# A change to a kernel

A Trainium2 kernel in Tile for eight cores. Each change is traced through the code before it is run; then its result is given, and at the end why.

## The inputs

From the reference program:

~~~python
kernel_name = 'mk_conv_preact_d1_conv_nchw768_r2_e411df'
_drawn_inputs = setup_float32
def setup_float32(seed: int=0):
    np.random.seed(seed)
    _w = jnp.asarray
    def _rec_inputs():
        import jax
        import jax.numpy as jnp
        _gk = jax.random.key(0)
        x = -0.0002221 + 1 * jax.random.normal(jax.random.fold_in(_gk, 1), (32, 384, 32, 32), jnp.float32)
        return x
    x = _rec_inputs()
    def _L0_conv_setup():
        import jax, jax.numpy as jnp
        import numpy as np
        DIM = 384
        HEADS = 12
        B, C, H, W = (32, DIM, 32, 32)
        key = jax.random.key(0)
        k1, k2, k3, k4 = jax.random.split(key, 4)
        x = jax.random.normal(k1, (B, C, H, W), dtype=jnp.float32)
        scale = 1.0 / np.sqrt(DIM)
        qkv_w = jax.random.normal(k2, (DIM, DIM), dtype=jnp.float32) * scale
        temp = jnp.ones((HEADS, 1), dtype=jnp.float32)
        out_w = jax.random.normal(k3, (DIM, DIM), dtype=jnp.float32) * scale
        out_b = jax.random.normal(k4, (DIM,), dtype=jnp.float32) * 0.01
        return {'x': x, 'qkv_w': qkv_w, 'temp': temp, 'out_w': out_w, 'out_b': out_b}
    _L0_conv_all = _L0_conv_setup()
    _L0_conv_in = {k: v for k, v in _L0_conv_all.items() if k in ('qkv_w', 'temp', 'out_w', 'out_b')}
    del _L0_conv_all
    return {'x': x, 'L0_conv_qkv_w': _L0_conv_in['qkv_w'], 'L0_conv_temp': _L0_conv_in['temp'], 'L0_conv_out_w': _L0_conv_in['out_w'], 'L0_conv_out_b': _L0_conv_in['out_b']}
def setup_float32(seed=0):
    import zlib
    import numpy as np
    out = dict(_drawn_inputs(seed))
    spreads = {'L0_conv_temp': (1.0, 0.6)}
    factors = {'L0_conv_out_b': 6.263}
    for name, (base, spread) in spreads.items():
        noise = np.random.default_rng([zlib.crc32(name.encode()), seed]).standard_normal(out[name].shape)
        drawn = base * np.exp(spread * noise) if base else spread * noise
        out[name] = jnp.asarray(drawn.astype(out[name].dtype))
    for name, factor in factors.items():
        out[name] = (out[name] * factor).astype(out[name].dtype)
    return out
def setup_inputs():
    return {k: jnp.asarray(v).astype(jnp.bfloat16) for k, v in setup_float32(0).items()}
~~~

## The kernel

This version passes the check below.

~~~python
from contextlib import ExitStack
from concourse import mybir
from concourse.libnrt import PhysicalAddress, get_dma_mask_from_physical, logical_to_physical_core_id
BF = mybir.dt.bfloat16
F32 = mybir.dt.float32
I32 = mybir.dt.int32
ET = mybir.EngineType
ALU = mybir.AluOpType
ACTF = mybir.ActivationFunctionType
AX = mybir.AxisListType
NB = 4
NLAND = 2
NWARM = 11
NPRE = 2
PIECES = [[[(0, 1), (1, 3)], [(0, 2), (2, 3)]]] * 2 + [[[(0, 3)], [(0, 2), (2, 3)]]] * (NB - 3) + [[[(0, 3)], [(0, 3)]]]
SEM = {}
FREE = 0
def pieces(b, u, s):
    return [(0, 1), (1, 2), (2, 3)] if (b, u, s) == (0, 0, 0) else PIECES[b][u]
def sender(b, s, u, k0):
    return min(s, 1) if (u, k0) == (1, 2) else s
for _b in range(NB):
    for _s in range(7):
        for _u in range(2):
            for _k, _ in pieces(_b, _u, _s):
                if sender(_b, _s, _u, _k) < _s:
                    SEM[_b, _s, _u, _k] = SEM[_b, 1, _u, _k]
                elif (_b - NLAND, _s, _u, _k) in SEM:
                    SEM[_b, _s, _u, _k] = SEM[_b - NLAND, _s, _u, _k]
                else:
                    SEM[_b, _s, _u, _k] = FREE
                    FREE += 1
def input_shard_spec():
    return {"x": (("core_a", "core_b", "hbm"), None, None, None)}
def _route(src, dst, node):
    return PhysicalAddress.from_phys(dst, node_id=node), get_dma_mask_from_physical(src, dst)
def kernel(tc, ins, outs):
    nc = tc.nc
    V, A, T, P = nc.vector, nc.scalar, nc.tensor, nc.gpsimd
    out = outs[0]
    o4 = out.rearrange("b (p k) (u v) w -> b u p k (v w)", k=3, u=2)
    x = ins["x"].rearrange("b (p k) h w -> b p k (h w)", k=3)
    with ExitStack() as es:
        cp = es.enter_context(tc.sbuf_pool(name="const", bufs=1))
        sb = es.enter_context(tc.sbuf_pool(name="sb", bufs=2))
        s1 = es.enter_context(tc.sbuf_pool(name="s1", bufs=1))
        ps = es.enter_context(tc.psum_pool(name="ps", bufs=1))
        def big(tag="e"):
            return ps.tile([128, 512], F32, tag=tag, name=tag, bufs=3)
        def small(shape, dt):
            return ps.tile(shape, dt, tag="sm", name="sm", bufs=2)
        xt = [cp.tile([128, 3, 1024], BF, name=f"x{b}") for b in range(NB)]
        land = [[cp.tile([128, 2, 1536], BF, name=f"land{r}_{s}") for s in range(7)] for r in range(NLAND)]
        qn = cp.tile([128, 3, 384], BF, name="qn")
        on = cp.tile([128, 3, 384], BF, name="on")
        tb = cp.tile([128, 12], BF, name="tb")
        bb = cp.tile([128, 3], BF, name="bb")
        for k in range(3):
            for u in range(2):
                nc.sync.dma_start(out=xt[0][:, k, u * 512:u * 512 + 512], in_=x[0, :, k, u * 512:u * 512 + 512])
        nc.sync.dma_start(out=qn[:], in_=ins["L0_conv_qkv_w"].rearrange("(j p) c -> p j c", p=128))
        nc.sync.dma_start(out=on[:], in_=ins["L0_conv_out_w"].rearrange("(p k) c -> p k c", k=3))
        nc.sync.dma_start(out=tb[:], in_=ins["L0_conv_temp"].rearrange("h o -> (h o)").partition_broadcast(128))
        nc.sync.dma_start(out=bb[:], in_=ins["L0_conv_out_b"].rearrange("(p k) -> p k", k=3))
        for b in range(1, NB):
            nc.sync.dma_start(out=xt[b][:], in_=x[b])
        ident = cp.tile([128, 128], BF, name="ident")
        G = cp.tile([128, 128], F32, name="G")
        Gd = cp.tile([128, 128], F32, name="Gd")
        Ga = cp.tile([128, 128], F32, name="Ga")
        msk = cp.tile([128, 3, 12], F32, name="msk")
        msk2 = cp.tile([128, 2, 12], F32, name="msk2")
        E = cp.tile([128, 384], BF, name="E")
        ones = cp.tile([128, 128], BF, name="ones")
        wrm = cp.tile([128, 512], BF, name="wrm")
        eps5 = cp.tile([128, 2], F32, name="eps5")
        eps8 = cp.tile([128, 24], F32, name="eps8")
        zero = cp.tile([1, 128], BF, name="zero")
        mhalf = cp.tile([128, 1], F32, name="mhalf")
        scr = cp.tile([128, 1], F32, name="scr")
        piTs = [cp.tile([128, 1024], BF, name=f"piT{i}") for i in range(2)]
        V.memset(wrm[:].bitcast(F32), 0.5)
        V.memset(scr[:], 1.0)
        V.memset(eps5[:, 0:1], 0.0)
        V.memset(eps5[:, 1:2], 1e-5)
        V.memset(eps8[:], 1e-8)
        V.memset(mhalf[:], -0.5)
        V.memset(ones[:], 1.0)
        V.memset(zero[:], 0.0)
        for t in piTs:
            V.memset(t[:].bitcast(F32), 0.0)
        ND = 2176.0 / 3072.0
        def band(t, pattern, mult, width):
            P.affine_select(out=t, in_=t, compare_op=ALU.is_ge, fill=0.0, base=0, pattern=pattern, channel_multiplier=mult)
            P.affine_select(out=t, in_=t, compare_op=ALU.is_ge, fill=0.0, base=width - 1,
                            pattern=[[-s, n] for s, n in pattern], channel_multiplier=-mult)
        P.memset(ident[:], 1.0)
        band(ident[:], [[-1, 128]], 1, 1)
        P.memset(G[:], 0.25)
        band(G[:].rearrange("p (g f) -> p g f", f=4), [[-4, 32], [0, 4]], 1, 4)
        P.tensor_scalar(out=Gd[:], in0=G[:], scalar1=ND, scalar2=None, op0=ALU.mult)
        P.tensor_scalar(out=Ga[:], in0=G[:], scalar1=1.0 / 3072.0, scalar2=None, op0=ALU.mult)
        P.memset(msk[:], 1.0)
        band(msk[:], [[128, 3], [-32, 12]], 1, 32)
        def late_consts():
            P.memset(msk2[:], 1.0)
            band(msk2[:].rearrange("p a (j h) -> p (a j) h", h=4), [[0, 6], [-32, 4]], 1, 32)
            P.memset(E[:], 1.0)
            band(E[:], [[1, 384]], -32, 32)
        bias = cp.tile([128, 3], F32, name="bias")
        maskt = cp.tile([128, 3, 12], F32, name="maskt")
        w1T = cp.tile([128, 3, 384], BF, name="w1T")
        w2T = cp.tile([128, 3, 3, 128], BF, name="w2T")
        cc = es.enter_context(tc.collective(replica_groups=[list(range(8))],
                                            shared_outs=[t[:] for lr in land for t in lr],
                                            sems=FREE + NB - NLAND))
        def warm(n, rhs=None):
            if n:
                pd = big()
                for _ in range(n):
                    T.matmul(pd[:], lhsT=wrm[:, :128], rhs=wrm[:] if rhs is None else rhs, start=True, stop=True)
        def bn(b, st, pieces, lo, hi):
            for n in range(lo, hi):
                k, a, e = pieces[n]
                V.bn_stats(out=st[:, n], in_=xt[b][:, k, a:e])
        FULL = [(k, u * 512, u * 512 + 512) for k in range(3) for u in range(2)]
        PART = [(0, 0, 512), (1, 0, 512), (1, 512, 640), (2, 0, 512), (2, 512, 1024)]
        def fold(b, st, pg):
            mv = sb.tile([128, 2], F32, name="mv")
            nm = sb.tile([128, 1], F32, name="nm")
            ve = sb.tile([128, 1], F32, name="ve")
            rs = sb.tile([128, 1], F32, name="rs")
            mh = sb.tile([128, 2], BF, name="mh")
            gs = sb.tile([128, 2], F32, name="gs")
            wp = sb.tile([128, 3, 384], BF, name="wp")
            def aggr():
                V.bn_aggr(out=mv[:], in_=st[:, 0:6 if b else 5])
            def ex2():
                V.scalar_tensor_tensor(out=mv[:, 1:2], in0=mv[:, 0:1], scalar=mv[:, 0:1], in1=mv[:, 1:2],
                                       op0=ALU.mult, op1=ALU.add)
            def group():
                if b:
                    T.matmul(pg[:], lhsT=G[:], rhs=eps5[:], start=True, stop=False)
                T.matmul(pg[:], lhsT=(G if b else Gd)[:], rhs=mv[:], start=False, stop=True)
            def evac():
                V.tensor_scalar(out=nm[:], in0=pg[:, 0:1], scalar1=pg[:, 0:1], scalar2=-1.0, op0=ALU.mult, op1=ALU.mult)
            def msq():
                V.tensor_copy(gs[:], pg[:])
            def var():
                V.tensor_scalar(out=ve[:], in0=nm[:], scalar1=(gs if b == 1 else pg)[:, 1:2], scalar2=1e-5, op0=ALU.add, op1=ALU.max)
                P.tensor_tensor(out=rs[:], in0=ve[:], in1=mhalf[:], op=ALU.pow)
            def mhi():
                V.tensor_copy(mh[:, 0:1], gs[:, 0:1])
            def mlo():
                V.tensor_tensor(out=mh[:, 1:2], in0=gs[:, 0:1], in1=mh[:, 0:1], op=ALU.subtract)
            def scale():
                for k in range(3):
                    (P if b == 1 else V).tensor_scalar(out=wp[:, k], in0=w1T[:, k], scalar1=rs[:], scalar2=None, op0=ALU.mult)
            return (wp, mh), [aggr, ex2, group, evac, msq, var, mhi, mlo, scale]
        def stats0():
            xb = xt[0]
            pg = small([128, 2], F32)
            late_consts()
            st = sb.tile([128, 6, 6], F32, name="st")
            sa = sb.tile([128, 2, 2], F32, name="sa")
            ja = s1.tile([128, 512], BF, name="ja")
            for n, (k, a, e) in enumerate([(0, 512, 1024), (1, 640, 1024)]):
                A.activation(out=ja[:, :e - a], in_=xb[:, k, a:e], func=ACTF.Identity, accum_out=sa[:, n, 0:1])
                A.activation(out=ja[:, :e - a], in_=xb[:, k, a:e], func=ACTF.Square, accum_out=sa[:, n, 1:2])
            T.matmul(pg[:], lhsT=G[:], rhs=eps5[:], start=True, stop=False)
            for n in range(2):
                T.matmul(pg[:], lhsT=Ga[:], rhs=sa[:, n], start=False, stop=False)
            def w1tr(k):
                pt = big("em"[k % 2])[:].bitcast(BF)
                for j in range(3):
                    T.transpose(pt[:, j * 128:(j + 1) * 128], qn[:, j, k:384:3], ident[:])
                A.copy(w1T[:, k], pt[:, :384])
            w1tr(0)
            bn(0, st, PART, 0, 5)
            res, steps = fold(0, st, pg)
            for f in steps[:3]:
                f()
            w1tr(1)
            w1tr(2)
            for f in steps[3:7]:
                f()
            V.tensor_copy(bias[:], bb[:])
            V.tensor_copy(maskt[:, 0], tb[:])
            steps[7]()
            for j in (2, 1, 0):
                V.tensor_tensor(out=maskt[:, j], in0=msk[:, j], in1=maskt[:, 0], op=ALU.mult)
            steps[8]()
            for j in range(3):
                pt = big("em"[j % 2])[:].bitcast(BF)
                for k in range(3):
                    T.transpose(pt[:, k * 128:(k + 1) * 128], on[:, k, j * 128:(j + 1) * 128], ident[:])
                A.mul(w2T[:, j].rearrange("p k m -> p (k m)"), pt[:, :384], -1.0)
            warm(NPRE)
            return res
        def sample(b, wp, mh, fill, more):
            xb = xt[b]
            if more:
                st1 = sb.tile([128, 6, 6], F32, name="st")
            nbn = iter(range(6))
            def stat(n=1):
                for _ in range(n if more else 0):
                    i = next(nbn)
                    bn(b + 1, st1, FULL, i, i + 1)
            w = sb.tile([128, 3, 1024], BF, name="w")
            wq = sb.tile([128, 3, 1024], BF, name="wq")
            wqT = sb.tile([128, 3, 8, 128], BF, name="wqT")
            nrm = sb.tile([128, 3, 2], F32, name="nrm")
            inv = sb.tile([128, 3], F32, name="inv")
            Bm = sb.tile([128, 3, 12], BF, name="Bm")
            nb = sb.tile([128, 3], F32, name="nb")
            pws, pts = {}, {}
            half = [slice(0, 512), slice(512, 1024)]
            def mm(j, u, ks=(0, 1, 2)):
                if 0 in ks:
                    pws[j, u] = big("em"[u])
                pw = pws[j, u]
                for k in ks:
                    T.matmul(pw[:], lhsT=wp[:, k, j * 128:(j + 1) * 128], rhs=xb[:, k, half[u]], start=(k == 0), stop=(k == 2))
            def sq(j, u):
                A.activation(out=wq[:, j, half[u]], in_=pws[j, u][:], func=ACTF.Square, bias=nb[:, j:j + 1],
                             accum_out=nrm[:, j, u:u + 1])
            def cpw(j, u, eng):
                if eng is not A:
                    eng.tensor_scalar(out=w[:, j, half[u]], in0=pws[j, u][:], scalar1=nb[:, j:j + 1], scalar2=None, op0=ALU.add)
                else:
                    A.activation(out=w[:, j, half[u]], in_=pws[j, u][:], func=ACTF.Identity, bias=nb[:, j:j + 1])
            def nadd(js):
                V.tensor_tensor(out=inv[:, js], in0=nrm[:, js, 0], in1=nrm[:, js, 1], op=ALU.add)
            def nmax(js):
                V.tensor_scalar(out=inv[:, js], in0=inv[:, js], scalar1=1e-24, scalar2=None, op0=ALU.max)
            def nboth(j):
                V.tensor_scalar(out=inv[:, j:j + 1], in0=nrm[:, j, 0:1], scalar1=nrm[:, j, 1:2], scalar2=1e-24,
                                op0=ALU.add, op1=ALU.max)
            def nrec(js):
                V.reciprocal(inv[:, js], inv[:, js])
            def nmask(js):
                n = js.stop - js.start
                V.tensor_tensor(out=Bm[:, js], in0=maskt[:, js], in1=inv[:, js].unsqueeze(2).to_broadcast([128, n, 12]),
                                op=ALU.mult)
            def tr(j):
                pt = pts[j] = big("eme"[j])[:].bitcast(BF)
                for t in range(8):
                    T.transpose(pt[:, t * 128:(t + 1) * 128], wq[:, j, t * 128:(t + 1) * 128], ident[:])
            def trc(j, eng, lo=0, hi=1024):
                o = wqT[:, j].rearrange("p t m -> p (t m)")[:, lo:hi]
                if eng is A:
                    A.copy(o, pts[j][:, lo:hi])
                else:
                    V.tensor_copy(o, pts[j][:, lo:hi])
            mm(0, 0, (0, 1))
            pb = small([128, 3, 2], F32)
            for j in range(3):
                for k in range(3):
                    T.matmul(pb[:, j], lhsT=wp[:, k, j * 128:(j + 1) * 128], rhs=mh[:], start=(k == 0), stop=(k == 2))
            mm(0, 0, (2,))
            V.tensor_reduce(out=nb[:], in_=pb[:], axis=AX.X, op=ALU.add, negate=True)
            for j, u in ((0, 1), (1, 0), (1, 1), (2, 0), (2, 1)):
                mm(j, u)
            for j in range(3):
                for u in range(2):
                    sq(j, u)
            js01, js2 = slice(0, 2), slice(2, 3)
            pss = small([128, 8, 12], F32)
            res = steps = None
            def step(i):
                if more:
                    steps[i]()
            if b:
                stat(2)
                cpw(0, 0, V)
                stat()
                cpw(0, 1, V)
                cpw(1, 0, V)
            else:
                res, steps = fold(1, st1, small([128, 2], F32))
                stat(4)
                cpw(0, 0, V)
                stat()
            nadd(js01)
            nmax(js01)
            nrec(js01)
            nmask(js01)
            if b == 0:
                stat()
            nboth(2)
            if b == 0:
                step(0)
            nrec(js2)
            nmask(js2)
            tr(0)
            if b:
                cpw(1, 1, A)
            else:
                step(1)
                cpw(0, 1, A)
                cpw(1, 0, A)
            cpw(2, 0, A)
            T.matmul(pss[:].rearrange("p t h -> p (t h)"), lhsT=zero[:], rhs=zero[:, :96], start=True, stop=False)
            for j in range(3):
                for t in range(8):
                    T.matmul(pss[:, t], lhsT=wq[:, j, t * 128:(t + 1) * 128], rhs=Bm[:, j], start=False,
                             stop=(j == 2 and t == 7))
            tr(1)
            if b == 0:
                step(2)
            tr(2)
            if b:
                trc(0, V)
            if b == 1:
                warm(2)
            mx = sb.tile([128, 8], F32, name="mx")
            V.tensor_reduce(out=mx[:], in_=pss[:], axis=AX.X, op=ALU.max)
            sc = sb.tile([128, 8, 12], F32, name="sc")
            V.tensor_tensor(out=sc[:], in0=pss[:], in1=mx[:].unsqueeze(2).to_broadcast([128, 8, 12]), op=ALU.subtract)
            A.activation(out=sc[:], in_=sc[:], func=ACTF.Exp)
            if b:
                stat()
            trc(1, A)
            if b:
                trc(2, A)
            else:
                trc(2, A, 0, 512)
            fill(False)
            cpw(2, 1, A)
            if b == 0:
                cpw(1, 1, A)
            fill(True)
            pd = small([128, 2, 12], F32)
            T.matmul(pd[:].rearrange("p a h -> p (a h)"), lhsT=G[:], rhs=eps8[:], start=True, stop=False)
            se = sb.tile([128, 8], F32, name="se")
            V.tensor_reduce(out=se[:], in_=sc[:], axis=AX.X, op=ALU.add)
            if b == 0:
                step(3)
            V.reciprocal(se[:], se[:])
            if b == 0:
                step(4)
            pi = sb.tile([128, 8, 12], BF, name="pi")
            V.tensor_tensor(out=pi[:], in0=sc[:], in1=se[:].unsqueeze(2).to_broadcast([128, 8, 12]), op=ALU.mult)
            piT = piTs[b % 2]
            ptp = small([12, 1024], BF)
            for t in range(8):
                T.transpose(ptp[:, t * 128:(t + 1) * 128], pi[:, t], ident[:])
            if b:
                stat()
            else:
                step(5)
                trc(0, V)
                trc(2, V, 512, 1024)
            V.tensor_copy(piT[0:12, :512], ptp[:, :512])
            if b:
                A.copy(piT[0:12, 512:], ptp[:, 512:])
                stat()
            else:
                V.tensor_copy(piT[0:12, 512:], ptp[:, 512:])
            y = sb.tile([128, 3, 1024], BF, name="y")
            ot = sb.tile([128, 2, 3, 512], BF, name="ot")
            pps, pos, pbs = {}, {}, {}
            pooled = more
            def expand(u, j):
                pps[u, j] = big()
                T.matmul(pps[u, j][:], lhsT=E[:, j * 128:(j + 1) * 128], rhs=piT[:, half[u]], start=True, stop=True)
            def resid(u, k):
                pos[u, k] = big("m")
                if u == 0 or not pooled:
                    T.matmul(pos[u, k][:], lhsT=ident[:], rhs=xb[:, k, half[u]], start=True, stop=False)
            def pe(u, j):
                pbs[u, j] = sb.tile([128, 512], BF, tag="pb", name="pb", bufs=4)
                if b:
                    A.mul(pbs[u, j][:], pps[u, j][:], na[:, j:j + 1])
                else:
                    A.copy(pbs[u, j][:], pps[u, j][:])
            def ym(u, j):
                V.tensor_tensor(out=y[:, j, half[u]], in0=w[:, j, half[u]], in1=pbs[u, j][:], op=ALU.mult)
            def yd(u, j):
                V.scalar_tensor_tensor(out=y[:, j, half[u]], in0=pps[u, j][:], scalar=na[:, j:j + 1], in1=w[:, j, half[u]],
                                       op0=ALU.mult, op1=ALU.mult)
            def mm2(u, k, js):
                if u == 1:
                    resid(1, k)
                for j in js:
                    T.matmul(pos[u, k][:], lhsT=ow[:, j, k], rhs=y[:, j, half[u]],
                             start=(pooled and u == 1 and j == js[0]), stop=(j == js[-1]))
            def ev(u, k):
                if u == 1 and pooled:
                    tmp = sb.tile([128, 512], BF, tag="tmp", name="tmp", bufs=3)
                    A.activation(out=tmp[:], in_=pos[u, k][:], func=ACTF.Identity, bias=bias[:, k:k + 1])
                    P.tensor_tensor(out=ot[:, u, k], in0=tmp[:], in1=xb[:, k, half[u]], op=ALU.add)
                else:
                    A.activation(out=ot[:, u, k], in_=pos[u, k][:], func=ACTF.Identity, bias=bias[:, k:k + 1])
            for t in range(8):
                T.matmul(pd[:], lhsT=ones[:], rhs=pi[:, t].unsqueeze(1).to_broadcast([128, 2, 12]), start=False, stop=False)
            for j in (0, 1, 2) if b else (1, 0, 2):
                for t in range(8):
                    T.matmul(pd[:, 0, 4 * j:4 * j + 4], lhsT=wqT[:, j, t], rhs=pi[:, t, 4 * j:4 * j + 4],
                             start=False, stop=(j == 2 and t == 7))
            for j in range(3):
                expand(0, j)
            if b:
                for k in range(3):
                    resid(0, k)
            else:
                for j in range(3):
                    pe(0, j)
                for k in range(2):
                    resid(0, k)
                    expand(1, k)
            dm = sb.tile([128, 2, 3, 4], F32, name="dm")
            ds = sb.tile([128, 2, 3], F32, name="ds")
            na = sb.tile([128, 3], F32, name="na")
            if b and more:
                res, steps = fold(b + 1, st1, small([128, 2], F32))
            V.tensor_tensor(out=dm[:].rearrange("p a j h -> p a (j h)"), in0=pd[:], in1=msk2[:], op=ALU.mult)
            if b:
                step(0)
            V.tensor_reduce(out=ds[:], in_=dm[:], axis=AX.X, op=ALU.add)
            if b:
                step(1)
            V.reciprocal(na[:], ds[:, 0])
            V.tensor_tensor(out=na[:], in0=ds[:, 1], in1=na[:], op=ALU.mult)
            if b == 0:
                ow = s1.tile([128, 3, 3, 128], BF, name="ow")
                def fw(j, ks, eng):
                    if eng is A:
                        A.mul(ow[:, j, ks], w2T[:, j, ks], na[:, j:j + 1])
                    else:
                        V.tensor_scalar(out=ow[:, j, ks], in0=w2T[:, j, ks], scalar1=na[:, j:j + 1], scalar2=None, op0=ALU.mult)
                k0, k12 = slice(0, 1), slice(1, 3)
                js = (0, 1, 2)
                fw(0, k0, V)
                fw(1, k0, V)
                ym(0, 0)
                ym(0, 1)
                fw(2, k0, A)
                ym(0, 2)
                for j in js:
                    T.matmul(pos[0, 0][:], lhsT=ow[:, j, 0], rhs=y[:, j, half[0]], start=False, stop=(j == 2))
                expand(1, 2)
                fw(2, k12, A)
                fw(0, k12, V)
                fw(1, k12, V)
                pe(1, 0)
                V.tensor_tensor(out=y[:, 2, half[1]], in0=pps[1, 2][:], in1=w[:, 2, half[1]], op=ALU.mult)
                step(6)
                ev(0, 0)
                mm2(0, 1, js)
                pe(1, 1)
                ym(1, 0)
                step(7)
                ym(1, 1)
                step(8)
                ev(0, 1)
                resid(0, 2)
                mm2(0, 2, js)
                ev(0, 2)
            else:
                ow = w2T
                js = (1, 0, 2)
                yd(0, 1)
                for j in (0, 2):
                    pe(0, j)
                step(2)
                step(3)
                ym(0, 0)
                step(4)
                ym(0, 2)
                step(5)
                expand(1, 1)
                for n, j in enumerate(js):
                    T.matmul(pos[0, 0][:], lhsT=ow[:, j, 0], rhs=y[:, j, half[0]], start=False, stop=(j == js[-1]))
                    if n < 2:
                        expand(1, (0, 2)[n])
                pe(1, 0)
                pe(1, 2)
                ev(0, 0)
                yd(1, 1)
                step(6)
                ym(1, 0)
                step(7)
                ym(1, 2)
                step(8)
                for k in (1, 2):
                    mm2(0, k, js)
                    ev(0, k)
            exchange(b, ot, PIECES[b][:1])
            for k in range(2):
                mm2(1, k, js)
                ev(1, k)
            def rest(evac):
                if evac:
                    ev(1, 2)
                    exchange(b, ot, [[], PIECES[b][1][1:] if more else PIECES[b][1]])
                else:
                    mm2(1, 2, js)
            if more:
                exchange(b, ot, [[], PIECES[b][1][:1]])
            else:
                rest(False)
                rest(True)
            return ot, rest, res
        def exchange(b, ot, halves):
            lr = land[b % NLAND]
            parts = [(u, k0, k1) for u, hs in enumerate(halves) for k0, k1 in hs]
            for arm in tc.SwitchCoreId([ET.Pool, ET.SP]):
                me = arm.logical % 8
                six = range(1, 7)
                base = arm.logical - me
                def own(u, k0, k1):
                    nc.sync.dma_start(out=o4[b, u, :, k0:k1], in_=ot[:, u, k0:k1])
                def engines(s):
                    src = logical_to_physical_core_id(base + 1 + s, arm.node_id_4)
                    return bin(get_dma_mask_from_physical(src, arm.pa.phys)).count("1")
                def got(s, u, k0, k1):
                    piece = lr[s][:, u, k0 * 512:k1 * 512]
                    for p0, p1 in pieces(b, u, s):
                        senders = [r for r in range(7) if sender(b, r, u, p0) == s]
                        if senders and k0 <= p0 and p1 <= k1:
                            cc.wait_inc(cc.sems[SEM[b, s, u, p0]], sum(engines(r) for r in senders),
                                        acquire=[lr[r][:, u, p0 * 512:p1 * 512] for r in senders])
                    nc.sync.dma_start(out=o4[4 * (s + 1) + b, u, :, k0:k1],
                                      in_=piece.rearrange("p (k f) -> p k f", f=512))
                if me == 0:
                    if b == 0 and parts[0][0] == 0:
                        cc.wait_entry_barrier(synchronizes=[])
                        own(0, 0, 1)
                        got(0, 0, 0, 1)
                        own(0, 1, 2)
                        got(0, 0, 1, 2)
                        own(0, 2, 3)
                        got(0, 0, 2, 3)
                        for p in parts:
                            for s in six:
                                got(s, *p)
                    else:
                        for p in parts:
                            own(*p)
                        for p in parts:
                            got(0, *p)
                        for p in parts:
                            for s in six:
                                got(s, *p)
                        if parts[-1] == (1, 2, 3) and 0 < b <= NB - NLAND:
                            for s in range(7):
                                dst = logical_to_physical_core_id(base + 1 + s, arm.node_id_4)
                                pa, mask = _route(arm.pa.phys, dst, arm.node_id_4)
                                cc.remote_sem_update(cc.sems[FREE + b - 1], pid=pa.pnc, routing_id=pa.rid,
                                                     dma_engine_mask=mask & -mask, release=[land[(b - 1) % NLAND][s][:]])
                else:
                    dst = logical_to_physical_core_id(base, arm.node_id_4)
                    pa, mask = _route(arm.pa.phys, dst, arm.node_id_4)
                    if b >= NLAND and parts[0][0] == 0:
                        cc.wait_inc(cc.sems[FREE + b - NLAND], 1, acquire=[], block_collective=True)
                    for u, k0, k1 in [(u, *p) for u, a, e in parts for p in pieces(b, u, me - 1) if a <= p[0] and p[1] <= e]:
                        cc.remote_dma(lr[me - 1][:, u, k0 * 512:k1 * 512], ot[:, u, k0:k1].rearrange("p k f -> p (k f)"),
                                      remote_sem=cc.sems[SEM[b, me - 1, u, k0]], pid=pa.pnc,
                                      routing_id=pa.rid, dma_engine_mask=mask)
        with tc.manual_schedule(engines={ET.PE, ET.Activation, ET.DVE, ET.Pool}):
            A.activation(out=scr[:], in_=scr[:], func=ACTF.Exp)
            warm(NWARM)
            nxt = stats0()
            fill = lambda evac: None
            for b in range(NB):
                ot, rest, nxt = sample(b, *nxt, fill, b + 1 < NB)
                fill = rest or (lambda evac: None)
~~~

## The check

Each version is built for the chip and then run in the instruction-level simulator with its race detector on. The run must end, and the outputs must be finite and agree with the reference within bounds. A version can fail by a data race, a semaphore race, a deadlock, NaN or inf, wrong values, a read of memory that it has not written, or a refusal by the build. The simulator fills memory that was never written with NaN and refuses most reads of bytes that still belong to an earlier tile. Tile gives a tile its slot at its first write; tiles of one tag take their slots in the order in which the code first writes them, while other ready work may be reordered; a deadlock over slots is found when the kernel is built. The race detector takes semaphore waits and drains, with what follows from them, as order. Queue order serves between TensorE's matmuls and transposes, except in the row-tile case below; on another engine it does not order a compute instruction's write after an earlier compute instruction's read, whatever the distance. It also counts as data races, when nothing orders them, two engines on one PSUM bank and 32-partition quadrant, reads included; two matmuls from different row tiles of one tiling mode into one bank and quadrant; and two Pool instructions in which different Q7 cores both read or both write the same 16 partitions, the cores being counted from each operand's start partition. A wait on an engine's compute instruction covers its earlier compute instructions. Most reads of SBUF or PSUM bytes last written under another tensor's name are refused, padding included.

## Change 1, to the kernel above

~~~diff
--- before.py
+++ after.py
@@ -12,11 +12,14 @@
 NLAND = 2
 NWARM = 11
 NPRE = 2
-PIECES = [[[(0, 1), (1, 3)], [(0, 2), (2, 3)]]] * 2 + [[[(0, 3)], [(0, 2), (2, 3)]]] * (NB - 3) + [[[(0, 3)], [(0, 3)]]]
 SEM = {}
 FREE = 0
 def pieces(b, u, s):
-    return [(0, 1), (1, 2), (2, 3)] if (b, u, s) == (0, 0, 0) else PIECES[b][u]
+    if u:
+        return [(0, 2), (2, 3)] if b + 1 < NB else [(0, 3)]
+    if s == 0:
+        return [(0, 1), (1, 3)] if b else [(0, 1), (1, 2), (2, 3)]
+    return [(0, 3)] if b else [(0, 1), (1, 3)]
 def sender(b, s, u, k0):
     return min(s, 1) if (u, k0) == (1, 2) else s
 for _b in range(NB):
@@ -113,7 +116,7 @@
         w2T = cp.tile([128, 3, 3, 128], BF, name="w2T")
         cc = es.enter_context(tc.collective(replica_groups=[list(range(8))],
                                             shared_outs=[t[:] for lr in land for t in lr],
-                                            sems=FREE + NB - NLAND))
+                                            sems=FREE + 1))
         def warm(n, rhs=None):
             if n:
                 pd = big()
@@ -312,7 +315,7 @@
             if b:
                 trc(0, V)
             if b == 1:
-                warm(2)
+                warm(1)
             mx = sb.tile([128, 8], F32, name="mx")
             V.tensor_reduce(out=mx[:], in_=pss[:], axis=AX.X, op=ALU.max)
             sc = sb.tile([128, 8, 12], F32, name="sc")
@@ -360,13 +363,13 @@
             y = sb.tile([128, 3, 1024], BF, name="y")
             ot = sb.tile([128, 2, 3, 512], BF, name="ot")
             pps, pos, pbs = {}, {}, {}
-            pooled = more
+            pooled = [(1, 0), (1, 1)] if more else []
             def expand(u, j):
                 pps[u, j] = big()
                 T.matmul(pps[u, j][:], lhsT=E[:, j * 128:(j + 1) * 128], rhs=piT[:, half[u]], start=True, stop=True)
             def resid(u, k):
                 pos[u, k] = big("m")
-                if u == 0 or not pooled:
+                if (u, k) not in pooled:
                     T.matmul(pos[u, k][:], lhsT=ident[:], rhs=xb[:, k, half[u]], start=True, stop=False)
             def pe(u, j):
                 pbs[u, j] = sb.tile([128, 512], BF, tag="pb", name="pb", bufs=4)
@@ -384,9 +387,9 @@
                     resid(1, k)
                 for j in js:
                     T.matmul(pos[u, k][:], lhsT=ow[:, j, k], rhs=y[:, j, half[u]],
-                             start=(pooled and u == 1 and j == js[0]), stop=(j == js[-1]))
+                             start=((u, k) in pooled and j == js[0]), stop=(j == js[-1]))
             def ev(u, k):
-                if u == 1 and pooled:
+                if (u, k) in pooled:
                     tmp = sb.tile([128, 512], BF, tag="tmp", name="tmp", bufs=3)
                     A.activation(out=tmp[:], in_=pos[u, k][:], func=ACTF.Identity, bias=bias[:, k:k + 1])
                     P.tensor_tensor(out=ot[:, u, k], in0=tmp[:], in1=xb[:, k, half[u]], op=ALU.add)
@@ -486,25 +489,26 @@
                 for k in (1, 2):
                     mm2(0, k, js)
                     ev(0, k)
-            exchange(b, ot, PIECES[b][:1])
+            exchange(b, ot, (0, 0, 3))
             for k in range(2):
                 mm2(1, k, js)
                 ev(1, k)
             def rest(evac):
                 if evac:
                     ev(1, 2)
-                    exchange(b, ot, [[], PIECES[b][1][1:] if more else PIECES[b][1]])
+                    exchange(b, ot, (1, 2, 3) if more else (1, 0, 3))
                 else:
                     mm2(1, 2, js)
             if more:
-                exchange(b, ot, [[], PIECES[b][1][:1]])
+                exchange(b, ot, (1, 0, 2))
             else:
                 rest(False)
                 rest(True)
             return ot, rest, res
-        def exchange(b, ot, halves):
+        def exchange(b, ot, part):
             lr = land[b % NLAND]
-            parts = [(u, k0, k1) for u, hs in enumerate(halves) for k0, k1 in hs]
+            def cut(s):
+                return [(part[0], k0, k1) for k0, k1 in pieces(b, part[0], s) if part[1] <= k0 and k1 <= part[2]]
             for arm in tc.SwitchCoreId([ET.Pool, ET.SP]):
                 me = arm.logical % 8
                 six = range(1, 7)
@@ -524,7 +528,7 @@
                     nc.sync.dma_start(out=o4[4 * (s + 1) + b, u, :, k0:k1],
                                       in_=piece.rearrange("p (k f) -> p k f", f=512))
                 if me == 0:
-                    if b == 0 and parts[0][0] == 0:
+                    if part == (0, 0, 3) and b == 0:
                         cc.wait_entry_barrier(synchronizes=[])
                         own(0, 0, 1)
                         got(0, 0, 0, 1)
@@ -532,29 +536,26 @@
                         got(0, 0, 1, 2)
                         own(0, 2, 3)
                         got(0, 0, 2, 3)
-                        for p in parts:
-                            for s in six:
-                                got(s, *p)
                     else:
-                        for p in parts:
+                        for p in cut(0):
                             own(*p)
-                        for p in parts:
+                        for p in cut(0):
                             got(0, *p)
-                        for p in parts:
-                            for s in six:
-                                got(s, *p)
-                        if parts[-1] == (1, 2, 3) and 0 < b <= NB - NLAND:
-                            for s in range(7):
-                                dst = logical_to_physical_core_id(base + 1 + s, arm.node_id_4)
-                                pa, mask = _route(arm.pa.phys, dst, arm.node_id_4)
-                                cc.remote_sem_update(cc.sems[FREE + b - 1], pid=pa.pnc, routing_id=pa.rid,
-                                                     dma_engine_mask=mask & -mask, release=[land[(b - 1) % NLAND][s][:]])
+                    for p in cut(1):
+                        for s in six:
+                            got(s, *p)
+                    if part == (1, 2, 3) and 0 < b <= NB - NLAND:
+                        for s in range(7):
+                            dst = logical_to_physical_core_id(base + 1 + s, arm.node_id_4)
+                            pa, mask = _route(arm.pa.phys, dst, arm.node_id_4)
+                            cc.remote_sem_update(cc.sems[FREE], pid=pa.pnc, routing_id=pa.rid,
+                                             dma_engine_mask=mask & -mask, release=[land[(b - 1) % NLAND][s][:]])
                 else:
                     dst = logical_to_physical_core_id(base, arm.node_id_4)
                     pa, mask = _route(arm.pa.phys, dst, arm.node_id_4)
-                    if b >= NLAND and parts[0][0] == 0:
-                        cc.wait_inc(cc.sems[FREE + b - NLAND], 1, acquire=[], block_collective=True)
-                    for u, k0, k1 in [(u, *p) for u, a, e in parts for p in pieces(b, u, me - 1) if a <= p[0] and p[1] <= e]:
+                    if b >= NLAND and part == (0, 0, 3):
+                        cc.wait_inc(cc.sems[FREE], 1, acquire=[], block_collective=True)
+                    for u, k0, k1 in cut(me - 1):
                         cc.remote_dma(lr[me - 1][:, u, k0 * 512:k1 * 512], ot[:, u, k0:k1].rearrange("p k f -> p (k f)"),
                                       remote_sem=cc.sems[SEM[b, me - 1, u, k0]], pid=pa.pnc,
                                       routing_id=pa.rid, dma_engine_mask=mask)
~~~

### Trace

1. The hunks in order.
 - `PIECES` goes; `pieces(b, u, s)` now depends on the sender `s`, so the keys of `SEM` and the value of `FREE` change.
 - `sems=FREE + NB - NLAND` becomes `FREE + 1`.
 - `warm(2)` becomes `warm(1)` in sample 1 (PSUM tag `e`).
 - `pooled` becomes a list of `(u, k)`, so `(1, 2)` takes the residual by matmul (tag `m`) and leaves through ScalarE, no longer through Pool and `tmp`.
 - `exchange` takes one tuple `part`, and `cut(s)` gives that sender's pieces.
 - The receiver's lists come from `cut(0)` and `cut(1)`.
 - The release uses `cc.sems[FREE]` for both b=1 and b=2, and both sender waits use that one semaphore.

2. Semaphore table, run by hand.
 - b=0, u=0: s=0 takes three; s=1..6 take k=0 and k=1, 12 in all. u=1: s=0 takes two, s=1 two, s=2..6 one each since k=2 aliases `SEM[0, 1, 1, 2]`; 9 in all. Sum 24.
 - b=1, u=0: s=0 takes two and the six others one each, 8. u=1 takes 9. FREE reaches 41.
 - b=2: s=0 k=0,1, the others k=0, and u=1 k=0,2 all have keys at b=0. Nothing is added.
 - b=3: s=0 k=0,1, the others k=0, and u=1 k=0 all have keys at b=1. Nothing is added.
 Allocation is 42 with the last index 41 = FREE, so no index is out of range.

3. Do sender and receiver agree on every piece?
 - b=0, `(0, 0, 3)`: core 1 sends k 0-1, 1-2, 2-3, and core 0 runs the three explicit `got(0, ...)` calls. Cores 2..7 send 0-1 and 1-3; `cut(1)` is `(0,0,1), (0,1,3)`. For s=3, `got(3,0,1,3)` loops over `pieces(0,0,3)` and meets only `(1, 3)`, so it waits once on `SEM[0,3,0,1]`.
 - b=1 and b=2, u=0: core 1 sends 0-1 and 1-3, matching `cut(0)`; the rest send 0-3, matching `cut(1)`.
 - u=1, b<3: `(1, 0, 2)` and `(1, 2, 3)` each cut to one piece for all senders. b=3: `(1, 0, 3)` cuts to `(1,0,3)`.
 The receiver list for s=1..6 may use `cut(1)` because `pieces` treats every nonzero s alike. `own` covers k 0-3 once in each half. No byte is sent twice and none is left unawaited.

4. Does the shared k=2 wait survive? In `got(1, 1, 2, 3)` the senders are r=1..6, and the wait covers the sum of their engine counts with all six regions in `acquire`. For s=2..6 the list is empty, and s=1 comes first in `six`. `sender` was not altered, and `(2, 3)` is in `pieces` for each r whenever b<3. For b=3, k0 is 0, so each sender has its own semaphore.

5. Reuse of data semaphores: can a b=2 increment arrive before core 0's b=0 wait on the same semaphore? The sender runs `cc.wait_inc(cc.sems[FREE], 1, acquire=[], block_collective=True)` at `part == (0, 0, 3)`, b=2, before any `remote_dma`. Core 0's update for b=1 carries `release=[land[0][s][:]]`, so it follows the output DMAs that read land[0], which follow the b=0 waits. For b=3 the second release carries land[1]. New reuse, such as `SEM[2,0,0,1]` after `SEM[0,0,0,1]`, lies under the same gate.

6. Placement of the release: `part == (1, 2, 3) and 0 < b <= 2`. The b=1 rest is emitted in sample 2's `fill(True)`, before `exchange(2, ot, (0, 0, 3))`; the b=2 rest in sample 3's `fill(True)`, before `exchange(3, ...)`. Two updates per sender meet two waits, so the counts balance.

7. One release semaphore for two rounds: can the second increment meet the first wait? Each `wait_inc` takes one further increment; the data semaphores already rely on that across rounds. The second update is written after core 0's `got` for b=2, `(1, 2, 3)`, whose waits cover all seven senders' b=2 DMAs. Each of those DMAs is issued after that sender's first `block_collective` wait. So the chain runs: update 1, sender wait 1, b=2 DMA, core 0's wait, update 2. The last link is the thin one. The `release` names only land[1], filled at b=1, so the link rests on the update following the waits in the arm's own sequence. The engine that carries `cc.wait_inc` is not printed, and the Trainium skill does not say. If the update ran ahead of those waits, two increments could be outstanding at wait 1. Both updates to one sender use the same core and the same lowest-bit engine; the Trainium skill's DMA page describes a semaphore increment as a strongly ordered write that lands after that engine's earlier writes. That would keep update 1 in front. The printed sequence gives the chain.

8. Does wait 2 protect land[1] for b=3? It needs the second increment, which follows the reads of land[1] by its `release`. A first increment alone does not meet the second wait.

9. The residual. For `(1, 2)` with more: `resid` allocates tag `m`, then the identity matmul has `start=True`; the three matmuls have `start` false as `(1, 2) in pooled` is false, and the last stops. `ev` adds only the bias on ScalarE, so x is added once. For `(1, 0)` and `(1, 1)`, `resid` only allocates, the first matmul starts, and Pool adds x. In the last sample the list is empty and all six take the identity matmul. For u=0 the explicit matmuls keep `start=False` after `resid(0, k)`. The PSUM page says the first matmul of a group clears its bank's bits; every group has exactly one.

10. Operands and slots. `ot[:, 1, 2]` is written in bf16 to SBUF by ScalarE from an fp32 bank, legal. `tmp` is used twice per sample on three slots. `mm2(1, 2)` runs in the next sample on captured `y`, `xb` and `pos`, and takes one tag `m` slot with `ev(1, 2)` following in `fill(True)`, as before. One warm matmul fewer leaves `pd` written and unread. Nothing here adds a slot holder.

11. Weighing. Piece lists, counts and accumulation close. The riskiest new access is the second `remote_sem_update` on `cc.sems[FREE]`, closed by `got(s, *p)` for `cut(1)` before it; a semaphore race is the remaining possibility if that sequence is not kept. The forecast is a pass.

Verdict before the run: it passes the check (chance of passing: 66 in 100).

### Result

The version failed with a semaphore race.

~~~text
concourse.bass_interp.WorkerRaceCondition: Worker process crashed during simulation: 2 (exit code 1), 3 (exit code 1), 4 (exit code 1), 5 (exit code 1), 6 (exit code 1), 8 (exit code 1)
Worker 2 raised bass_rust.SemaphoreRace: core 0 (I-15015) increments semaphore 142:collective_41_88 from 1 to 2 and is ordered neither after Pool (I-131212)'s wait for it >= 1 nor after core 0 (I-9688) (incremented it to 1), which that wait counted: on hardware it may land first and be what that wait saw instead.
(The other workers' errors are in this exception's `raised`, and on stderr.)
~~~

## Trying a fix

Slot 41 in the message is `cc.sems[FREE]`, where the change put both releases. Core 0's I-15015 takes it from 1 to 2; I-9688 took it to 1, which worker 2's Pool wait I-131212 counted. The update at b=2 has `release` on `land[1]` alone, so it follows the b=1 reads. The b=2 `got` waits are declarations that hold accesses to `land[0]` but not update 2, so step 7's link from core 0's b=2 waits to update 2 is missing. The shared lowest-bit engine does not order the increments either. A repair must order update 2 behind the first wait or behind the increment which that wait counted, or separate the rounds. Adding `land[0]` to the second release could order it, but would tie freeing `land[1]` to b=2 arrivals; one slot per round adds no such dependence.

~~~diff
--- before.py
+++ after.py
@@ -117,5 +117,5 @@
         cc = es.enter_context(tc.collective(replica_groups=[list(range(8))],
                                             shared_outs=[t[:] for lr in land for t in lr],
-                                            sems=FREE + 1))
+                                            sems=FREE + NB - NLAND))
         def warm(n, rhs=None):
             if n:
@@ -549,5 +549,5 @@
                             dst = logical_to_physical_core_id(base + 1 + s, arm.node_id_4)
                             pa, mask = _route(arm.pa.phys, dst, arm.node_id_4)
-                            cc.remote_sem_update(cc.sems[FREE], pid=pa.pnc, routing_id=pa.rid,
+                            cc.remote_sem_update(cc.sems[FREE + b - 1], pid=pa.pnc, routing_id=pa.rid,
                                              dma_engine_mask=mask & -mask, release=[land[(b - 1) % NLAND][s][:]])
                 else:
@@ -555,5 +555,5 @@
                     pa, mask = _route(arm.pa.phys, dst, arm.node_id_4)
                     if b >= NLAND and part == (0, 0, 3):
-                        cc.wait_inc(cc.sems[FREE], 1, acquire=[], block_collective=True)
+                        cc.wait_inc(cc.sems[FREE + b - NLAND], 1, acquire=[], block_collective=True)
                     for u, k0, k1 in cut(me - 1):
                         cc.remote_dma(lr[me - 1][:, u, k0 * 512:k1 * 512], ot[:, u, k0:k1].rearrange("p k f -> p (k f)"),
~~~

Slot 41 now receives only the b=1 update and its b=2 wait, slot 42 only the b=2 update and its b=3 wait. Each gets one increment per sender, so no later one can replace the counted one. The total is 43, below the 49 of the kernel that passed. Reused data slots stay behind the blocking waits. The remaining risk is a hidden fault in the new piece lists or the `(1, 2)` residual, whose counts and start flags agree. Chance of passing: 93 in 100.

The patched version passed the check.

The pass confirms that one release semaphore per round cures the fault: the counted wait has no later increment. The patched version was not run on a chip. It gives up the change's shared slot, one semaphore more, and keeps the rest; no other place needs mending. The try's "does not order the increments either" holds for the detector; on a chip, one engine's semaphore increment lands after its earlier writes, so the shared engine would order the two if they are issued in code order.

## Why change 1 failed

An increment is safe when it is ordered after the wait that did not count it, or after the increments which that wait counted; this is how the race detector judges a wait for at least a count. The second update is ordered after neither. Before the change, `cc.sems[FREE + b - 1]` and `cc.sems[FREE + b - NLAND]` gave each round its own semaphore, so no later increment could reach the first wait.

The Trainium skill's DMA page says a semaphore increment lands after every earlier write of its engine, and both updates take the same `mask & -mask` bit. If issued in code order, the first then lands first; the detector does not credit this. In that case the race would do no harm on a chip (not run). The message says that on hardware the second may land first.

The trace in hindsight. Step 7 asked the right question and closed it wrongly. It rested its last link on "the update following the waits in the arm's own sequence", which assumed that `cc.wait_inc` without `block_collective` holds what comes after it. Here it holds accesses to its `acquire` buffers but not the second update, whose `release` names another one.

Its remark that the data semaphores "already rely on that across rounds" is true of the counting but gives no order here: their reuse lies behind the sender's blocking wait, as step 5 says, and the second update has no such wait before it. Step 7's use of strong ordering describes the chip, not the order the detector takes.

Step 6's count of two updates against two waits is right but says nothing of order. Step 2's sums, 24 and 41, recount correctly. Step 11 named the right access and the right alternative, then forecast a pass. Its claim that `got(s, *p)` for `cut(1)` closes that access is false for the same reason as step 7's last link.

To carry over. When a change merges per-round semaphores into one, check that each later increment is ordered after the earlier wait, or after the increments which that wait counted, for instance through the buffers in its own `release` or a blocking wait; a declared wait that acquires another buffer does not by itself give such order.
